# A change to a kernel

A Trainium2 kernel in raw Bass. Each change is traced through the code before it is run; then its result is given, and at the end why.

## The inputs

From the reference program:

~~~python
kernel_name = 'mk_gnn_preln_d2_gnn_r8_3ab9ff'
~~~

The reference program's inputs, by name, type and shape:

~~~text
x: float32 [12500, 64]
src: int32 [400000]
dst: int32 [400000]
edge_attr_64: float32 [400000, 64]
edge_weight: float32 [400000]
L0_gnn_W: float32 [64, 64]
L0_gnn_b: float32 [64]
L1_gnn_global_attr: float32 [512, 64]
L1_gnn_W1: float32 [192, 64]
L1_gnn_b1: float32 [64]
L1_gnn_W2: float32 [64, 64]
L1_gnn_b2: float32 [64]
L1_gnn_W3: float32 [64, 64]
L1_gnn_b3: float32 [64]
L1_gnn_g1: float32 [64]
L1_gnn_bt1: float32 [64]
L1_gnn_g2: float32 [64]
L1_gnn_bt2: float32 [64]
L1_gnn_g3: float32 [64]
L1_gnn_bt3: float32 [64]
~~~

## The kernel

This version passes the check below. Parts that the changes do not touch are left out, as marked.

~~~python
import concourse.bass as bass
from concourse import mybir
from contextlib import ExitStack
N = 12500
E = 400000
D = 64
P = 128
B = -(-N // P)
LAST = N - (B - 1) * P
NPAD = B * P
T = 25
CH = P * T
C = E // CH
G = 5
GT = T // G
K = GT
R = NPAD + P
NG = 7
GB = B // NG
GC = GB * D
GP = GB // 2
COLS = B // 2 * P
BAD = P - LAST
HALF = GC // 2
EPS = 1e-5
assert C * CH == E and C % 2 == 1 and B % (2 * NG) == 0 and T % K == 0
def gnn_kernel(nc, x, src, dst, ea, ew, w0, b0, gattr, w1, b1, w2, b2, w3, b3, g1, bt1, g2, bt2, g3, bt3, out):
    f32, bf16, i32 = mybir.dt.float32, mybir.dt.bfloat16, mybir.dt.int32
    ALU, ACT, AX = mybir.AluOpType, mybir.ActivationFunctionType, mybir.AxisListType
    ds = bass.ds
    src_v = src.rearrange("(c t) -> c t", t=T)
    dst_v = dst.rearrange("(c t) -> c t", t=T)
    ew_v = ew.rearrange("(c t) -> c t", t=T)
    ea_v = ea.rearrange("(c t) d -> c (t d)", t=T)
    dst_chunks = dst.rearrange("(c e) -> c e", e=CH)
    h_tab = nc.dram_tensor("h_tab", [P, B * D], f32).ap()
    h_rows = h_tab.rearrange("p (b d) -> (p b) d", d=D)
    sum_tab = nc.dram_tensor("sum_tab", [K * R, D], f32).ap()
    span_d = nc.dram_tensor("span_d", [C, 4], i32).ap()
    base_d = nc.dram_tensor("base_d", [C, 1], f32).ap()
    ctx = ExitStack()
    with ctx:
        def sb(name, shape, dt=f32):
            return ctx.enter_context(nc.sbuf_tensor(name, shape, dt))
        def sem(name):
            return ctx.enter_context(nc.semaphore(name))
        X = sb("X", [P, B * D])
        acc = sb("acc", [P, (B + 1) * D])
        Rl = sb("Rl", [P, COLS])
        rows_sb = sb("rows_sb", [P, 6 * T * D])
        by_parity = rows_sb[:, :].rearrange("p (k q n) -> p k q n", k=3, q=2)
        ea_s = by_parity[:, 0]
# ... lines 53 to 55 left out
        hrow = Rl[:, 0:2 * GC].rearrange("p (q n) -> p q n", q=2)
        src_i = sb("src_i", [P, 2, T], i32)
        dst_i = sb("dst_i", [P, 2, T], i32)
        ew_s = sb("ew_s", [P, 2, T])
# ... lines 60 to 86 left out
        pid_f = sb("pid_f", [P, 1])
        pmod_i = sb("pmod_i", [P, 1], i32)
        pmod_f = sb("pmod_f", [P, 1])
        kmod = sb("kmod", [P, 1])
        spare_row = sb("spare_row", [P, 1])
        ident = sb("ident", [P, P])
        ident_b = sb("ident_b", [P, P], bf16)
        fold = sb("fold", [P, P])
        before = sb("before", [P, P])
        sel_i = Rl[0:2 * T, 0:T * P].bitcast(i32)
        sel = sb("sel", [2 * T, T * P], bf16)
        pw_i = sb("pw_i", [P, 1], i32)
        pw_b = sb("pw_b", [P, 1], i32)
        pw_h = sb("pw_h", [P, 1], bf16)
        pw_f = pw_b[:, :].bitcast(f32)
        thr = sb("thr", [P, 1])
        dst_all = rows_sb[0:C, 0:CH].bitcast(i32)
        mm_i = sb("mm_i", [P, 2], i32)
        mm_f = sb("mm_f", [P, 1])
        mm_s = sb("mm_s", [P, 2], i32)
        span_f = sb("span_f", [P, 4])
        span_i = sb("span_i", [P, 4], i32)
        base_f = sb("base_f", [P, 1])
        spans = sb("spans", [1, C * 4], i32)
        bases = sb("bases", [P, C])
        Wd = sb("Wd", [P, 5, P])
        w1c = sb("w1c", [D, P])
        gcol = sb("gcol", [D, 1])
        brow = sb("brow", [P, D])
        vecs = sb("vecs", [P, 9])
        Ws = sb("Ws", [P, P])
        hg = sb("hg", [P, 2, GC])
        xc = sb("xc", [P, 2, GC])
        sq = sb("sq", [P, 2, GC])
        tsum = sb("tsum", [P, GC])
        ve = sb("ve", [P, GC])
        hT = sb("hT", [P, 2, GC])
        ln_s = sb("ln_s", [P, GB])
        ln_m = sb("ln_m", [P, GB])
        ln_v = sb("ln_v", [P, 2, GB])
        ln_r = sb("ln_r", [P, 2, GB])
        ln_q = sb("ln_q", [P, GB])
        eps_t = sb("eps_t", [P, 1])
        rc = sb("rc", [P, B])
        st = sb("st", [P, 16])
        bias = sb("bias", [P, 3])
        PS = ctx.enter_context(nc.psum_tensor("PS", [P, 8 * 512], f32))
        def bank(n, width, parts_n=P):
            return PS[0:parts_n, n * 512:n * 512 + width]
# ... lines 136 to 142 left out
        T_all = PS[:, 0:GC]
        V_ps = [PS[:, 1024 + j * 128:1024 + (j + 1) * 128] for j in range(GP)]
        V_all = PS[:, 1024:1024 + GC]
        Z_ps = [bank(4, HALF), bank(5, HALF)]
        small_ps = bank(6, 8)
        s_in = sem("inputs_loaded")
        s_w = sem("weights_loaded")
        s_da = sem("dst_loaded")
        s_zero = sem("zeros_ready")
        s_tabz = sem("tables_zeroed")
        s_iota = sem("iotas_ready")
        s_const = sem("constants_ready")
        s_sp = sem("spans_in_sbuf")
        s_spo = sem("spans_stored")
        s_spl = sem("spans_loaded")
        s_nw = sem("window_counts_ready")
        s_cum = sem("windows_summed")
        s_xc = sem("centred")
        s_sq = sem("squared")
        s_var = sem("variance_ready")
        s_std = sem("deviation_ready")
        s_h = sem("h_ready")
        s_hTp = sem("h_transposed")
        s_hTs = sem("h_transposed_in_sbuf")
        s_Hp = sem("h_table_product")
        s_Hs = sem("h_table_rows_in_sbuf")
        s_Ho = [sem("h_table_stored_even"), sem("h_table_stored_odd")]
        s_ldA = [sem("edges_loaded_even"), sem("edges_loaded_odd")]
        s_ldB = [sem("dst_weights_loaded_even"), sem("dst_weights_loaded_odd")]
# ... lines 172 to 186 left out
        s_sidx = sem("scatter_rows_ready")
        s_pace = sem("pool_passed_a_wait")
        s_free = sem("scatter_slots_free")
        s_g = [sem("gathered_even"), sem("gathered_odd")]
        s_tab = [sem(f"table_{k}_added") for k in range(K)]
# ... lines 192 to 211 left out
        s_wr = sem("next_weights_ready")
        s_b1 = sem("first_bias_ready")
        s_y = sem("normed_ready")
        s_yT = sem("normed_transposed")
        s_o = sem("out_rows_ready")
        s_out = [sem("out_stored_even"), sem("out_stored_odd")]
        block = ctx.enter_context(nc.Block())
        @block.sync
        def _(sp):
            sp.dma_start(dst_all, dst_chunks).then_inc(s_da, 16)
            sp.wait_ge(s_zero, 1)
            sp.dma_start(X[:, 0:(B - 1) * D].rearrange("p (b d) -> p b d", d=D),
                         x[0:(B - 1) * P, :].rearrange("(b p) d -> p b d", p=P)).then_inc(s_in, 16)
            sp.dma_start(X[0:LAST, (B - 1) * D:B * D], x[(B - 1) * P:N, :]).then_inc(s_in, 16)
            for n, w in enumerate((w0, w1[0:D, :], w1[D:2 * D, :], w2, w3)):
                for o in (0, D):
                    sp.dma_start(Wd[o:o + D, n, o:o + D], w).then_inc(s_w, 16)
            with nc.allow_non_contiguous_dma(reason="columns of 64 values"):
                for n, v in enumerate((b1, b2, b3, g1, g2, g3, bt1, bt2, bt3)):
                    for o in (0, D):
                        sp.dma_start(vecs[o:o + D, n:n + 1], v.rearrange("(d o) -> d o", o=1)).then_inc(s_w, 16)
                sp.dma_start(gcol[:, :], gattr[0:1, :].rearrange("o d -> d o")).then_inc(s_w, 16)
            for o in (0, D):
                sp.dma_start(w1c[:, o:o + D], w1[2 * D:3 * D, :]).then_inc(s_w, 16)
            sp.dma_start(brow[:, :], b0.rearrange("(o d) -> o d", o=1).broadcast_to([P, D])).then_inc(s_w, 16)
            def load_edges(c, q):
                rows = ds(c * P, P)
                sp.dma_start(src_i[:, q, :], src_v[rows, :]).then_inc(s_ldA[q], 16)
                sp.dma_start(ea_s[:, q, :], ea_v[rows, :]).then_inc(s_ldA[q], 16)
            def load_dst(c, q):
                rows = ds(c * P, P)
                sp.dma_start(dst_i[:, q, :], dst_v[rows, :]).then_inc(s_ldB[q], 16)
                sp.dma_start(ew_s[:, q, :], ew_v[rows, :]).then_inc(s_ldB[q], 16)
            sp.wait_ge(s_nw, 1)
            load_edges(0, 0)
            load_dst(0, 0)
            load_edges(1, 1)
            sp.wait_ge(s_sp, 1)
            sp.dma_start(span_d, span_i[0:C, :]).then_inc(s_spo, 16)
            sp.dma_start(base_d, base_f[0:C, :]).then_inc(s_spo, 16)
            sp.wait_ge(s_spo, 32)
            sp.dma_start(spans[:, :], span_d.rearrange("(o c) f -> o (c f)", o=1)).then_inc(s_spl, 16)
            with nc.allow_non_contiguous_dma(reason="one row for all partitions"):
                sp.dma_start(bases[:, :], base_d.rearrange("(o c) f -> o (c f)", o=1).broadcast_to([P, C])).then_inc(s_spl, 16)
            for i in range(NG):
                sp.wait_ge(s_Hs, i + 2)
                sp.dma_start(h_tab[:, i * GC:(i + 1) * GC], hrow[:, i % 2, :]).then_inc(s_Ho[i % 2], 16)
            def load_next(c, q):
                sp.wait_ge(s_sidx, c - 1)
                load_edges(c, q)
                sp.wait_ge(s_win, c)
                load_dst(c - 1, 1 - q)
            with sp.Fori(0, (C - 3) // 2) as i:
                load_next(2 * i + 2, 0)
                load_next(2 * i + 3, 1)
            load_next(C - 1, 0)
            sp.wait_ge(s_win, C)
            load_dst(C - 1, 0)
            for k in range(K):
                sp.wait_ge(s_tab[k], 16 * G * C)
            tabs = sum_tab.rearrange("(k r) d -> k (r d)", k=K)[:, 0:NPAD * D].rearrange("k (p b d) -> p k (b d)", p=P, b=B)
            def load_tables(i, q):
                for k in range(K):
                    sp.dma_start(tg[:, q, k, :], tabs[:, k, ds(i * GC, GC)]).then_inc(s_tg[q], 16)
            sp.wait_ge(s_win, C + 2)
            load_tables(0, 0)
# ... lines 278 to 286 left out
            for i in range(NG):
                sp.wait_ge(s_o, i + 1)
                rows = tg[:, i % 2, 0, :].rearrange("p (b d) -> p b d", d=D)
                nb = GB if i < NG - 1 else GB - 1
                sp.dma_start(o_v[:, i * GB:i * GB + nb, :], rows[:, 0:nb, :]).then_inc(s_out[i % 2], 16)
            sp.dma_start(out[(B - 1) * P:N, :], tg[0:LAST, (NG - 1) % 2, 0, GC - D:GC]).then_inc(s_out[(NG - 1) % 2], 16)
            sp.wait_ge(s_out[0], 16 * 5)
            sp.wait_ge(s_out[1], 16 * 3)
        @block.gpsimd
        def _(pool):
            nc.gpsimd.iota(iota_i[:, :], pattern=[[1, P]], base=0, channel_multiplier=0)
            nc.gpsimd.iota(pid_i[:, :], pattern=[[0, 1]], base=0, channel_multiplier=1)
            nc.gpsimd.iota(pw_i[:, :], pattern=[[0, 1]], base=190, channel_multiplier=-1)
            nc.gpsimd.iota(sel_i, pattern=[[1, T], [0, P]], base=0, channel_multiplier=0).then_inc(s_iota, 1)
            pool.wait_ge(s_zero, 1)
            for k in range(K):
                pool.dma_start(sum_tab[k * R:(k + 1) * R, :].rearrange("(p b) d -> p (b d)", p=P),
                               acc[:, :]).then_inc(s_tabz, 16)
            pool.wait_ge(s_tabz, 16 * K)
            def scatter(c, q, first=False):
                pool.wait_ge(s_sidx, c + 1)
                pool.wait_ge(s_Us, G * (c + 1) + 2)
                for t in range(T):
                    k, g = t % K, t // K
                    if not (first and g == 0):
                        pool.wait_ge(s_tab[k], 16 * (G * c + g))
                        pool.sem_inc(s_pace, 1)
                    pool.indirect_dma_start(
                        out=sum_tab, out_offset=bass.IndirectOffsetOnAxis(ap=sidx[:, q, t:t + 1], axis=0),
                        in_=ust[:, q, t * D:(t + 1) * D], in_offset=None,
                        element_offset=k * R * D, compute_op=ALU.add).then_inc(s_tab[k], 16)
                    if t == K - 1 and not first:
                        pool.sem_inc(s_free, 1)
            def gather(c, q):
                pool.wait_ge(s_gidx, c + 1)
                pool.wait_ge(s_win, c + 1)
                pool.sem_inc(s_pace, 1)
                for t in range(T):
                    pool.indirect_dma_start(
                        out=gat[:, q, t * D:(t + 1) * D], out_offset=None, in_=h_rows,
                        in_offset=bass.IndirectOffsetOnAxis(ap=gidx[:, q, t:t + 1], axis=0)).then_inc(s_g[q], 16)
            scatter(0, 0, first=True)
            pool.wait_ge(s_Ho[0], 16 * 4)
            pool.wait_ge(s_Ho[1], 16 * 3)
            gather(0, 0)
            with pool.Fori(0, (C - 1) // 2) as i:
                gather(2 * i + 1, 1)
                scatter(2 * i + 1, 1)
                gather(2 * i + 2, 0)
                scatter(2 * i + 2, 0)
        @block.scalar
        def _(act):
            act.wait_ge(s_const, 1)
            def square(n, q):
                act.wait_ge(s_xc, n + 1)
                nc.scalar.activation(sq[:, q, :], xc[:, q, :], ACT.Square).then_inc(s_sq, 1)
            def deviation(n, q):
                act.wait_ge(s_var, n + 1)
                nc.scalar.activation(ln_r[:, q, :], ln_v[:, q, :], ACT.Sqrt, bias=eps_t[:, :], scale=1.0 / D).then_inc(s_std, 1)
            def transposed_h(n):
                act.wait_ge(s_hTp, n + 1)
                nc.scalar.copy(hT[:, 0, :], T_all).then_inc(s_hTs, 1)
            def table_step(i, q):
                square(i + 1, 1 - q)
                deviation(i, q)
                transposed_h(i)
            square(0, 0)
            with act.Fori(0, (NG - 1) // 2) as i:
                table_step(2 * i, 0)
                table_step(2 * i + 1, 1)
            deviation(NG - 1, 0)
            transposed_h(NG - 1)
            def round_messages(c, q):
                for k in range(3):
                    act.wait_ge(s_md, 3 * c + k + 1)
                    nc.scalar.copy(msg_p[:, :, k, :], gat[:, q, :].rearrange("p (t d) -> p t d", d=D)).then_inc(s_mr, 1)
            def stage(c, q, loads):
                act.wait_ge(s_ldA[q], loads)
                for k in range(3):
                    if k:
                        act.wait_ge(s_ed, 2 * c + k)
                    nc.scalar.copy(ea_p[:, k, :], ea_s[:, q, :]).then_inc(s_er, 1)
                act.wait_ge(s_free, c + 1)
                for g in range(G):
                    b = (q + g) % 2
                    act.wait_ge(s_U, G * c + g + 3)
                    nc.scalar.copy(ust[:, q, g * GT * D:(g + 1) * GT * D], u_ps[b])
                    nc.scalar.copy(pw_s[:, g * GT:(g + 1) * GT], pw_ps[b]).then_inc(s_Us, 1)
            stage(0, 0, 32)
            stage(1, 1, 32)
            with act.Fori(0, (C - 3) // 2) as i:
                round_messages(2 * i, 0)
                stage(2 * i + 2, 0, 32 * i + 64)
                round_messages(2 * i + 1, 1)
                stage(2 * i + 3, 1, 32 * i + 64)
            round_messages(C - 3, 0)
            stage(C - 1, 0, 32 * ((C + 1) // 2))
            round_messages(C - 2, 1)
            round_messages(C - 1, 0)
            act.wait_ge(s_b1, 1)
            def first_layer(i):
                transposed_h(i + NG)
                act.wait_ge(s_vTp, i + 2)
                nc.scalar.copy(hT[:, 1, :], V_all).then_inc(s_vTs, 1)
                for h in range(2):
                    act.wait_ge(s_z, 2 * i + h + 1)
                    nc.scalar.activation(Rl[:, ds(i * GC + h * HALF, HALF)], Z_ps[h], ACT.Relu,
                                         bias=bias[:, 0:1]).then_inc(s_r, 1)
            square(NG, 0)
            with act.Fori(0, (NG - 1) // 2) as i:
# ... lines 397 to 402 left out
            for n in range(3):
                if n:
                    act.wait_ge(s_wr, n)
                    with act.Fori(0, NG) as i:
                        for h in range(2):
                            act.wait_ge(s_z, 2 * NG * n + 2 * i + h + 1)
                            nc.scalar.activation(Rl[:, ds(i * GC + h * HALF, HALF)], Z_ps[h], ACT.Relu,
                                                 bias=bias[:, n:n + 1]).then_inc(s_r, 1)
                act.wait_ge(s_mean, n + 1)
                nc.scalar.activation(acc[:, 0:COLS - BAD], Rl[:, 0:COLS - BAD], ACT.Square, bias=st[:, 2:3],
                                     accum_out=st[:, 3:4])
                nc.scalar.activation(acc[0:D, COLS - BAD:COLS], Rl[0:D, COLS - BAD:COLS], ACT.Square,
                                     bias=st[0:D, 2:3], accum_out=st[0:D, 4:5]).then_inc(s_dev, 1)
                act.wait_ge(s_vs, n + 1)
                nc.scalar.activation(st[:, 7:8], st[:, 6:7], ACT.Sqrt, bias=eps_t[:, :], scale=1.0 / N).then_inc(s_sd, 1)
        @block.vector
        def _(dve):
            V = nc.vector
            def fence():
                V.drain()
            def by_block(a):
                return a.rearrange("p (b d) -> p b d", d=D)
# ... lines 425 to 430 left out
            V.memset(eps_t[:, :], EPS)
            V.drain().then_inc(s_zero, 1)
            dve.wait_ge(s_iota, 1)
            V.tensor_copy(iota_f[:, :], iota_i[:, :])
# ... lines 435 to 453 left out
            V.tensor_scalar(sel[:, :], sel_i, kmod[0:2 * T, :], None, ALU.is_equal)
            V.drain().then_inc(s_const, 1)
            V.drain().then_inc(s_U, 2)
            V.drain().then_inc(s_Us, 2)
            V.drain().then_inc(s_M, 2)
            V.drain().then_inc(s_cm, 2)
            V.drain().then_inc(s_cu, 1)
            V.drain().then_inc(s_free, 2)
            V.drain().then_inc(s_Sm, G)
            V.drain().then_inc(s_acc, 1)
            V.drain().then_inc(s_win, 2)
            V.drain().then_inc(s_Hs, 1)
            V.drain().then_inc(s_vTp, 1)
            dve.wait_ge(s_da, 16)
            V.tensor_reduce(mm_i[0:C, 0:1], dst_all, AX.X, ALU.min)
            V.tensor_reduce(mm_i[0:C, 1:2], dst_all, AX.X, ALU.max)
            fence()
            V.tensor_single_scalar(mm_s[0:C, :], mm_i[0:C, :], 7, ALU.arith_shift_right)
            V.memset(span_f[0:C, 3:4], 0.0)
            fence()
            V.tensor_copy(span_f[0:C, 0:1], mm_s[0:C, 0:1])
            V.tensor_copy(mm_f[0:C, :], mm_s[0:C, 1:2])
            fence()
            V.scalar_tensor_tensor(out=span_f[0:C, 1:2], in0=mm_f[0:C, :], scalar=1.0, in1=span_f[0:C, 0:1],
                                   op0=ALU.add, op1=ALU.subtract)
            V.tensor_scalar(base_f[0:C, :], span_f[0:C, 0:1], float(P), None, ALU.mult)
            V.drain().then_inc(s_nw, 1)
            dve.wait_ge(s_w, 16 * 32)
            dve.wait_ge(s_cum, 1)
            V.tensor_copy(span_f[0:C, 2:3], small_ps[0:C, 0:1])
            V.tensor_tensor(bias[:, 0:1], small_ps[:, 1:2], vecs[:, 0:1], ALU.add).then_inc(s_b1, 1)
            fence()
            V.tensor_copy(span_i[0:C, :], span_f[0:C, :]).then_inc(s_sp, 1)
            def centre(i, q, second=False):
                xg = X[:, ds(i * GC, GC)]
                if second:
                    V.tensor_tensor(xg, xg, acc[:, ds(i * GC, GC)], ALU.add)
                    fence()
                V.tensor_reduce(ln_s[:, :], by_block(xg), AX.X, ALU.add)
                fence()
                V.tensor_scalar(ln_m[:, :], ln_s[:, :], 1.0 / D, None, ALU.mult)
                fence()
                V.tensor_tensor(by_block(xc[:, q, :]), by_block(xg), ln_m[:, :].unsqueeze(2).broadcast_to([P, GB, D]),
                                ALU.subtract).then_inc(s_xc, 1)
            def normalise(n, q):
                dve.wait_ge(s_sq, n + 1)
                V.tensor_reduce(ln_v[:, q, :], by_block(sq[:, q, :]), AX.X, ALU.add).then_inc(s_var, 1)
                dve.wait_ge(s_std, n + 1)
                V.reciprocal(ln_q[:, :], ln_r[:, q, :])
                fence()
                V.scalar_tensor_tensor(out=by_block(hg[:, q, :]), in0=by_block(xc[:, q, :]), scalar=0.0,
                                       in1=ln_q[:, :].unsqueeze(2).broadcast_to([P, GB, D]),
                                       op0=ALU.max, op1=ALU.mult).then_inc(s_h, 1)
            def table_rows(i):
                dve.wait_ge(s_Hp, i + 1)
                if i >= 2:
                    dve.wait_ge(s_Ho[i % 2], 16 * (i // 2))
                V.tensor_tensor(by_block(hrow[:, i % 2, :]), by_block(V_all),
                                brow[:, :].unsqueeze(1).broadcast_to([P, GB, D]), ALU.add).then_inc(s_Hs, 1)
            dve.wait_ge(s_in, 32)
            centre(0, 0)
            for i in range(NG):
                if i + 1 < NG:
                    centre(i + 1, (i + 1) % 2)
                normalise(i, i % 2)
                if i:
                    table_rows(i - 1)
            table_rows(NG - 1)
            def prepare(c, q, loads):
                dve.wait_ge(s_ldA[q], loads)
                V.tensor_single_scalar(hi_i[:, :], src_i[:, q, :], 7, ALU.arith_shift_right)
                V.tensor_single_scalar(lo_i[:, :], src_i[:, q, :], P - 1, ALU.bitwise_and)
                fence()
                V.tensor_copy(hi_f[:, :], hi_i[:, :])
                V.tensor_copy(lo_f[:, :], lo_i[:, :])
                fence()
                V.tensor_scalar(parts[:, 0:T], hi_f[:, :], float(P), None, ALU.mult)
                V.tensor_copy(parts[:, T:2 * T], lo_f[:, :])
                V.scalar_tensor_tensor(out=src_f[:, :], in0=hi_f[:, :], scalar=float(P), in1=lo_f[:, :],
                                       op0=ALU.mult, op1=ALU.add)
                V.scalar_tensor_tensor(out=row_f[:, :], in0=lo_f[:, :], scalar=float(B), in1=hi_f[:, :],
                                       op0=ALU.mult, op1=ALU.add)
                V.drain().then_inc(s_parts, 1)
                V.tensor_copy(gidx[:, q, :], row_f[:, :]).then_inc(s_gidx, 1)
                for k in range(2):
                    dve.wait_ge(s_er, 3 * c + k + 1)
                    V.tensor_tensor(ea_s[:, q, :], ea_s[:, q, :], ea_p[:, k, :], ALU.subtract).then_inc(s_ed, 1)
                dve.wait_ge(s_pT, c + 1)
                V.tensor_copy(partsT[:, :], ptT_ps[0:2 * T, :]).then_inc(s_pTs, 1)
                for g in range(G):
                    b = (q + g) % 2
                    n = G * c + g
                    dve.wait_ge(s_cm, n + 1)
                    tiles = slice(g * GT, (g + 1) * GT)
                    V.tensor_tensor(oh_lo[:, b, :].rearrange("p (t i) -> p t i", i=P),
                                    iota_b[:, :].unsqueeze(1).broadcast_to([P, GT, P]),
                                    lo_f[:, tiles].unsqueeze(2).broadcast_to([P, GT, P]), ALU.is_equal)
                    V.tensor_tensor(oh_hi[:, b, :].rearrange("p (t i) -> p t i", i=B),
                                    iota_b[:, 0:B].unsqueeze(1).broadcast_to([P, GT, B]),
                                    hi_f[:, tiles].unsqueeze(2).broadcast_to([P, GT, B]), ALU.is_equal).then_inc(s_oh, 1)
                    dve.wait_ge(s_bc, n + 1)
                    dve.wait_ge(s_U, n + 1)
                    V.tensor_tensor(Mt[:, b, :].rearrange("p (t i) -> p t i", i=P),
                                    bc_ps[b].rearrange("p (t i) -> p t i", i=P),
                                    src_f[:, g * GT:(g + 1) * GT].unsqueeze(2).broadcast_to([P, GT, P]),
                                    ALU.is_equal).then_inc(s_M, 1)
                dve.wait_ge(s_cm, G * (c + 1) + 2)
                V.tensor_tensor(cnt[:, :], cnt[:, :], cnt_ps, ALU.add).then_inc(s_cu, 1)
                dve.wait_ge(s_Us, G * (c + 1) + 2)
                V.tensor_scalar(flag[:, :], pw_s[:, :], thr[:, :], None, ALU.is_lt)
                V.tensor_scalar(row_f[:, :], row_f[:, :], spare_row[:, :], None, ALU.subtract)
                fence()
                V.tensor_tensor(row_f[:, :], row_f[:, :], flag[:, :], ALU.mult)
                fence()
                dve.wait_ge(s_free, c + 1)
                V.tensor_scalar(sidx[:, q, :], row_f[:, :], spare_row[:, :], None, ALU.add).then_inc(s_sidx, 1)
            def windows(c, q, pairs):
                dve.wait_ge(s_ldB[q], 32 * pairs)
                dve.wait_ge(s_g[q], 16 * T * pairs)
                rows = gat[:, q, :].rearrange("p (t d) -> p t d", d=D)
                V.tensor_tensor(rows, rows, ew_s[:, q, :].unsqueeze(2).broadcast_to([P, T, D]), ALU.mult).then_inc(s_md, 1)
                V.tensor_copy(drel[:, :], dst_i[:, q, :])
                fence()
                V.tensor_scalar(drel[:, :], drel[:, :], bases[:, ds(c, 1)], None, ALU.subtract)
                fence()
                for k in range(2):
                    dve.wait_ge(s_mr, 3 * c + k + 1)
                    V.tensor_tensor(rows, rows, msg_p[:, :, k, :], ALU.subtract).then_inc(s_md, 1)
                first = dve.value_load(spans[0:1, ds(4 * c, 1)], min_val=0, max_val=B - 1)
                count = dve.value_load(spans[0:1, ds(4 * c + 1, 1)], min_val=1, max_val=B)
                done = dve.value_load(spans[0:1, ds(4 * c + 2, 1)], min_val=0, max_val=B * C)
                with dve.Fori(0, count) as j:
                    for g in range(G):
                        dve.wait_ge(s_Sm, (done + j) * G + g + 1)
                        V.tensor_tensor(St[:, g, :].rearrange("p (t i) -> p t i", i=P),
                                        iota_b[:, :].unsqueeze(1).broadcast_to([P, GT, P]),
                                        drel[:, g * GT:(g + 1) * GT].unsqueeze(2).broadcast_to([P, GT, P]),
                                        ALU.is_equal).then_inc(s_S, 1)
                    dve.wait_ge(s_Sm, (done + j) * G + 2 * G)
                    V.tensor_scalar(drel[:, :], drel[:, :], float(P), None, ALU.subtract)
                    a = acc[:, ds(nc.s_assert_within(first + j, min_val=0, max_val=B - 1) * D, D)]
                    V.tensor_reduce(wsum[:, :], win_ps.rearrange("p (k d) -> p d k", k=3), AX.X, ALU.add).then_inc(s_acc, 1)
                    fence()
                    V.tensor_tensor(a, a, wsum[:, :], ALU.add)
                    fence()
                V.drain().then_inc(s_win, 1)
            dve.wait_ge(s_spl, 32)
            prepare(0, 0, 32)
            prepare(1, 1, 32)
            with dve.Fori(0, (C - 3) // 2) as i:
                windows(2 * i, 0, i + 1)
                prepare(2 * i + 2, 0, 32 * i + 64)
                windows(2 * i + 1, 1, i + 1)
                prepare(2 * i + 3, 1, 32 * i + 64)
            windows(C - 3, 0, (C - 1) // 2)
            prepare(C - 1, 0, 32 * ((C + 1) // 2))
# ... lines 610 to 614 left out
            def mean_edges(i, q, loads):
                dve.wait_ge(s_tg[q], 16 * K * loads)
                V.tensor_tensor(tsum[:, :], tg[:, q, 0, :], tg[:, q, 1, :], ALU.add)
                for k in range(2, K):
                    fence()
                    V.tensor_tensor(tsum[:, :], tsum[:, :], tg[:, q, k, :], ALU.add)
                fence()
                dve.wait_ge(s_vTp, i + 1)
                V.tensor_tensor(by_block(ve[:, :]), by_block(tsum[:, :]),
                                rc[:, ds(i * GB, GB)].unsqueeze(2).broadcast_to([P, GB, D]), ALU.mult).then_inc(s_v, 1)
            fence()
            centre(0, 0, second=True)
            with dve.Fori(0, (NG - 1) // 2) as i:
                for q in range(2):
                    n = 2 * i + q
                    centre(n + 1, 1 - q, second=True)
                    dve.wait_ge(s_hTp, NG + n - 1)
                    normalise(NG + n, q)
                    mean_edges(n, q, i + 1)
            normalise(2 * NG - 1, 0)
            mean_edges(NG - 1, 0, (NG + 1) // 2)
            for n in range(3):
                dve.wait_ge(s_r, 2 * NG * (n + 1))
                V.memset(Rl[D:P, COLS - BAD:COLS], 0.0)
                fence()
                V.tensor_reduce(st[:, 0:1], Rl[:, :], AX.X, ALU.add).then_inc(s_sum, 1)
                dve.wait_ge(s_tot, n + 1)
                V.tensor_scalar(st[:, 1:2], small_ps[:, 2:3], 1.0 / N, None, ALU.mult)
                V.tensor_scalar(st[:, 2:3], small_ps[:, 2:3], -1.0 / N, None, ALU.mult).then_inc(s_mean, 1)
                dve.wait_ge(s_dev, n + 1)
                V.tensor_tensor(st[:, 5:6], st[:, 3:4], st[:, 4:5], ALU.add).then_inc(s_vp, 1)
                dve.wait_ge(s_vt, n + 1)
                V.tensor_copy(st[:, 6:7], small_ps[:, 3:4]).then_inc(s_vs, 1)
                dve.wait_ge(s_sd, n + 1)
                V.reciprocal(st[:, 8:9], st[:, 7:8])
# ... lines 650 to 653 left out
                fence()
                V.tensor_tensor(st[:, 11:12], vecs[:, 6 + n:7 + n], st[:, 10:11], ALU.subtract).then_inc(s_bn, 1)
                if n < 2:
                    V.tensor_scalar(Ws[:, :], Wd[:, 3 + n, :], st[:, 9:10], None, ALU.mult)
                    dve.wait_ge(s_bp, n + 1)
                    V.tensor_tensor(bias[:, n + 1:n + 2], small_ps[:, 4:5], vecs[:, n + 1:n + 2], ALU.add).then_inc(s_wr, 1)
            fence()
            for i in range(NG):
                V.tensor_scalar(hg[:, i % 2, :], Rl[:, i * GC:(i + 1) * GC], st[:, 9:10], st[:, 11:12],
                                ALU.mult, ALU.add).then_inc(s_y, 1)
                dve.wait_ge(s_yT, i + 1)
                if i >= 2:
                    dve.wait_ge(s_out[i % 2], 16 * (i // 2))
                V.tensor_tensor(tg[:, i % 2, 0, :], X[:, i * GC:(i + 1) * GC], T_all, ALU.add).then_inc(s_o, 1)
        @block.tensor
        def _(pe):
            mm = nc.tensor.matmul
            pe.wait_ge(s_const, 1)
            pe.wait_ge(s_nw, 1)
            pe.wait_ge(s_w, 16 * 32)
            mm(small_ps[0:C, 0:1], before[0:C, 0:C], span_f[0:C, 1:2], start=True, stop=True)
            mm(small_ps[:, 1:2], w1c[:, :], gcol[:, :], start=True, stop=True).then_inc(s_cum, 1)
            def transpose_h(q):
                for j in range(GP):
                    last = nc.tensor.transpose(T_ps[j], hg[:, q, j * P:(j + 1) * P], ident[:, :])
                return last
            def table_product(i, q):
                pe.wait_ge(s_h, i + 1)
                transpose_h(q).then_inc(s_hTp, 1)
                pe.wait_ge(s_hTs, i + 1)
                pe.wait_ge(s_Hs, i + 1)
                for j in range(GP):
                    last = mm(V_ps[j], hT[:, 0, j * P:(j + 1) * P], Wd[:, 0, :], start=True, stop=True)
                last.then_inc(s_Hp, 1)
            with pe.Fori(0, (NG - 1) // 2) as i:
                table_product(2 * i, 0)
                table_product(2 * i + 1, 1)
            table_product(NG - 1, 0)
            def broadcast(c, q, g):
                b = (q + g) % 2
                pe.wait_ge(s_M, G * c + g + 1)
                for j in range(GT):
                    t = g * GT + j
                    last = mm(bc_ps[b][:, j * P:(j + 1) * P], sel[:, t * P:(t + 1) * P], partsT[:, :], start=True, stop=True)
                last.then_inc(s_bc, 1)
            def prepare(c, q):
                pe.wait_ge(s_parts, c + 1)
                pe.wait_ge(s_cu, c + 1)
                nc.tensor.transpose(ptT_ps, parts[:, :], ident_b[:, :]).then_inc(s_pT, 1)
                pe.wait_ge(s_pTs, c + 1)
                broadcast(c, q, 0)
                broadcast(c, q, 1)
                for g in range(G):
                    b = (q + g) % 2
                    n = G * c + g
                    pe.wait_ge(s_M, n + 3)
                    pe.wait_ge(s_Us, n + 1)
                    if g == 0:
                        pe.wait_ge(s_er, 3 * c + 3)
                    for j in range(GT):
                        t = g * GT + j
                        mask = Mt[:, b, j * P:(j + 1) * P]
                        for k in range(3):
                            mm(u_ps[b][:, j * D:(j + 1) * D], mask, ea_p[:, k, t * D:(t + 1) * D], start=(k == 0), stop=(k == 2))
                        last = mm(pw_ps[b][:, j:j + 1], mask, pw_h[:, :], start=True, stop=True)
                    last.then_inc(s_U, 1)
                    pe.wait_ge(s_oh, n + 1)
                    for j in range(GT):
                        t = g * GT + j
                        last = mm(cnt_ps, oh_lo[:, b, j * P:(j + 1) * P], oh_hi[:, b, j * B:(j + 1) * B],
                                  start=(t == 0), stop=(t == T - 1))
                    last.then_inc(s_cm, 1)
                    if g + 2 < G:
                        broadcast(c, q, g + 2)
            def windows(c, q):
                pe.wait_ge(s_mr, 3 * c + 3)
                count = pe.value_load(spans[0:1, ds(4 * c + 1, 1)], min_val=1, max_val=B)
                done = pe.value_load(spans[0:1, ds(4 * c + 2, 1)], min_val=0, max_val=B * C)
                with pe.Fori(0, count) as j:
                    pe.wait_ge(s_acc, done + j + 1)
                    for g in range(G):
                        pe.wait_ge(s_S, (done + j) * G + g + 1)
                        for t in range(GT):
                            e = g * GT + t
                            last = mm(win_ps, St[:, g, t * P:(t + 1) * P], msg_p[:, e, :, :],
                                      start=(e == 0), stop=(e == T - 1))
                        last.then_inc(s_Sm, 1)
            pe.wait_ge(s_spl, 32)
            prepare(0, 0)
            prepare(1, 1)
            with pe.Fori(0, (C - 3) // 2) as i:
                windows(2 * i, 0)
                prepare(2 * i + 2, 0)
                windows(2 * i + 1, 1)
                prepare(2 * i + 3, 1)
            windows(C - 3, 0)
            prepare(C - 1, 0)
            windows(C - 2, 1)
            windows(C - 1, 0)
            def first_layer(i, q):
                pe.wait_ge(s_h, NG + i + 1)
                transpose_h(q).then_inc(s_hTp, 1)
                pe.wait_ge(s_v, i + 1)
                for j in range(GP):
                    last = nc.tensor.transpose(V_ps[j], ve[:, j * P:(j + 1) * P], ident[:, :])
                last.then_inc(s_vTp, 1)
                pe.wait_ge(s_hTs, NG + i + 1)
                pe.wait_ge(s_vTs, i + 1)
                for h in range(2):
                    cols = slice(h * HALF, (h + 1) * HALF)
                    mm(Z_ps[h], Wd[:, 1, :], hT[:, 0, cols], start=True, stop=False)
                    mm(Z_ps[h], Wd[:, 2, :], hT[:, 1, cols], start=False, stop=True).then_inc(s_z, 1)
            with pe.Fori(0, (NG - 1) // 2) as i:
                first_layer(2 * i, 0)
                first_layer(2 * i + 1, 1)
            first_layer(NG - 1, 0)
            for n in range(3):
                if n:
                    pe.wait_ge(s_wr, n)
                    with pe.Fori(0, NG) as i:
                        for h in range(2):
                            pe.wait_ge(s_r, 2 * NG * n + 2 * i + h - 1)
                            mm(Z_ps[h], Ws[:, :], Rl[:, ds(i * GC + h * HALF, HALF)], start=True, stop=True).then_inc(s_z, 1)
                pe.wait_ge(s_sum, n + 1)
                mm(small_ps[:, 2:3], fold[:, :], st[:, 0:1], start=True, stop=True).then_inc(s_tot, 1)
                pe.wait_ge(s_vp, n + 1)
                mm(small_ps[:, 3:4], fold[:, :], st[:, 5:6], start=True, stop=True).then_inc(s_vt, 1)
                if n < 2:
                    pe.wait_ge(s_bn, n + 1)
                    mm(small_ps[:, 4:5], Wd[:, 3 + n, :], st[:, 11:12], start=True, stop=True).then_inc(s_bp, 1)
            for i in range(NG):
                pe.wait_ge(s_y, i + 1)
                transpose_h(i % 2).then_inc(s_yT, 1)
_INS = ["x", "src", "dst", "edge_attr_64", "edge_weight", "L0_gnn_W", "L0_gnn_b", "L1_gnn_global_attr",
        "L1_gnn_W1", "L1_gnn_b1", "L1_gnn_W2", "L1_gnn_b2", "L1_gnn_W3", "L1_gnn_b3",
        "L1_gnn_g1", "L1_gnn_bt1", "L1_gnn_g2", "L1_gnn_bt2", "L1_gnn_g3", "L1_gnn_bt3"]
def kernel(**inputs):
# ... lines 791 to 795 left out
    for name in _INS:
        a = np.ascontiguousarray(inputs[name])
        arrays[f"in_{name}"] = a
        args.append(nc.dram_tensor(f"in_{name}", a.shape, mybir.dt.from_np(a.dtype), kind="ExternalInput").ap())
    out = nc.dram_tensor("out_0", (N, D), mybir.dt.float32, kind="ExternalOutput").ap()
# ... lines 801 to 804 left out
~~~

## The check

Each version is built for the chip and then run in the instruction-level simulator with its race detector on. The run must end, and the outputs must be finite and agree with the reference within bounds. A version can fail by a data race, a semaphore race, a deadlock, NaN or inf, wrong values, a read of memory that it has not written, or a refusal by the build. The simulator fills memory that was never written with NaN and refuses most reads of bytes that still belong to an earlier tile. The race detector takes semaphore waits and drains, with what follows from them, as order. Queue order serves between TensorE's matmuls and transposes, except in the row-tile case below; on another engine it does not order a compute instruction's write after an earlier compute instruction's read, whatever the distance. It also counts as data races, when nothing orders them, two engines on one PSUM bank and 32-partition quadrant, reads included; two matmuls from different row tiles of one tiling mode into one bank and quadrant; and two Pool instructions in which different Q7 cores both read or both write the same 16 partitions, the cores being counted from each operand's start partition. A wait on an engine's compute instruction covers its earlier compute instructions. Most reads of SBUF or PSUM bytes last written under another tensor's name are refused, padding included.

## Change 1, to the kernel above

~~~diff
--- before.py
+++ after.py
@@ -93,14 +93,14 @@
         ident_b = sb("ident_b", [P, P], bf16)
         fold = sb("fold", [P, P])
         before = sb("before", [P, P])
-        sel_i = Rl[0:2 * T, 0:T * P].bitcast(i32)
+        sel_i = rows_sb[0:2 * T, 4 * T * D:4 * T * D + T * P].bitcast(i32)
         sel = sb("sel", [2 * T, T * P], bf16)
         pw_i = sb("pw_i", [P, 1], i32)
         pw_b = sb("pw_b", [P, 1], i32)
         pw_h = sb("pw_h", [P, 1], bf16)
         pw_f = pw_b[:, :].bitcast(f32)
         thr = sb("thr", [P, 1])
-        dst_all = rows_sb[0:C, 0:CH].bitcast(i32)
+        dst_all = rows_sb[0:C, 2 * T * D:2 * T * D + CH].bitcast(i32)
         mm_i = sb("mm_i", [P, 2], i32)
         mm_f = sb("mm_f", [P, 1])
         mm_s = sb("mm_s", [P, 2], i32)
@@ -149,7 +149,6 @@
         s_w = sem("weights_loaded")
         s_da = sem("dst_loaded")
         s_zero = sem("zeros_ready")
-        s_tabz = sem("tables_zeroed")
         s_iota = sem("iotas_ready")
         s_const = sem("constants_ready")
         s_sp = sem("spans_in_sbuf")
@@ -218,7 +217,16 @@
         block = ctx.enter_context(nc.Block())
         @block.sync
         def _(sp):
-            sp.dma_start(dst_all, dst_chunks).then_inc(s_da, 16)
+            def load_edges(c, q):
+                rows = ds(c * P, P)
+                sp.dma_start(src_i[:, q, :], src_v[rows, :]).then_inc(s_ldA[q], 16)
+                sp.dma_start(ea_s[:, q, :], ea_v[rows, :]).then_inc(s_ldA[q], 16)
+            def load_dst(c, q):
+                rows = ds(c * P, P)
+                sp.dma_start(dst_i[:, q, :], dst_v[rows, :]).then_inc(s_ldB[q], 16)
+                sp.dma_start(ew_s[:, q, :], ew_v[rows, :]).then_inc(s_ldB[q], 16)
+            load_edges(0, 0)
+            load_edges(1, 1)
             sp.wait_ge(s_zero, 1)
             sp.dma_start(X[:, 0:(B - 1) * D].rearrange("p (b d) -> p b d", d=D),
                          x[0:(B - 1) * P, :].rearrange("(b p) d -> p b d", p=P)).then_inc(s_in, 16)
@@ -234,18 +242,11 @@
             for o in (0, D):
                 sp.dma_start(w1c[:, o:o + D], w1[2 * D:3 * D, :]).then_inc(s_w, 16)
             sp.dma_start(brow[:, :], b0.rearrange("(o d) -> o d", o=1).broadcast_to([P, D])).then_inc(s_w, 16)
-            def load_edges(c, q):
-                rows = ds(c * P, P)
-                sp.dma_start(src_i[:, q, :], src_v[rows, :]).then_inc(s_ldA[q], 16)
-                sp.dma_start(ea_s[:, q, :], ea_v[rows, :]).then_inc(s_ldA[q], 16)
-            def load_dst(c, q):
-                rows = ds(c * P, P)
-                sp.dma_start(dst_i[:, q, :], dst_v[rows, :]).then_inc(s_ldB[q], 16)
-                sp.dma_start(ew_s[:, q, :], ew_v[rows, :]).then_inc(s_ldB[q], 16)
-            sp.wait_ge(s_nw, 1)
-            load_edges(0, 0)
+            sp.dma_start(dst_all, dst_chunks).then_inc(s_da, 16)
             load_dst(0, 0)
-            load_edges(1, 1)
+            for i in range(NG):
+                sp.wait_ge(s_Hs, i + 2)
+                sp.dma_start(h_tab[:, i * GC:(i + 1) * GC], hrow[:, i % 2, :]).then_inc(s_Ho[i % 2], 16)
             sp.wait_ge(s_sp, 1)
             sp.dma_start(span_d, span_i[0:C, :]).then_inc(s_spo, 16)
             sp.dma_start(base_d, base_f[0:C, :]).then_inc(s_spo, 16)
@@ -253,9 +254,6 @@
             sp.dma_start(spans[:, :], span_d.rearrange("(o c) f -> o (c f)", o=1)).then_inc(s_spl, 16)
             with nc.allow_non_contiguous_dma(reason="one row for all partitions"):
                 sp.dma_start(bases[:, :], base_d.rearrange("(o c) f -> o (c f)", o=1).broadcast_to([P, C])).then_inc(s_spl, 16)
-            for i in range(NG):
-                sp.wait_ge(s_Hs, i + 2)
-                sp.dma_start(h_tab[:, i * GC:(i + 1) * GC], hrow[:, i % 2, :]).then_inc(s_Ho[i % 2], 16)
             def load_next(c, q):
                 sp.wait_ge(s_sidx, c - 1)
                 load_edges(c, q)
@@ -268,7 +266,7 @@
             sp.wait_ge(s_win, C)
             load_dst(C - 1, 0)
             for k in range(K):
-                sp.wait_ge(s_tab[k], 16 * G * C)
+                sp.wait_ge(s_tab[k], 16 * G * C + 16)
             tabs = sum_tab.rearrange("(k r) d -> k (r d)", k=K)[:, 0:NPAD * D].rearrange("k (p b d) -> p k (b d)", p=P, b=B)
             def load_tables(i, q):
                 for k in range(K):
@@ -301,16 +299,14 @@
             pool.wait_ge(s_zero, 1)
             for k in range(K):
                 pool.dma_start(sum_tab[k * R:(k + 1) * R, :].rearrange("(p b) d -> p (b d)", p=P),
-                               acc[:, :]).then_inc(s_tabz, 16)
-            pool.wait_ge(s_tabz, 16 * K)
+                               acc[:, :]).then_inc(s_tab[k], 16)
             def scatter(c, q, first=False):
                 pool.wait_ge(s_sidx, c + 1)
                 pool.wait_ge(s_Us, G * (c + 1) + 2)
                 for t in range(T):
                     k, g = t % K, t // K
-                    if not (first and g == 0):
-                        pool.wait_ge(s_tab[k], 16 * (G * c + g))
-                        pool.sem_inc(s_pace, 1)
+                    pool.wait_ge(s_tab[k], 16 * (G * c + g) + 16)
+                    pool.sem_inc(s_pace, 1)
                     pool.indirect_dma_start(
                         out=sum_tab, out_offset=bass.IndirectOffsetOnAxis(ap=sidx[:, q, t:t + 1], axis=0),
                         in_=ust[:, q, t * D:(t + 1) * D], in_offset=None,
@@ -326,36 +322,21 @@
                         out=gat[:, q, t * D:(t + 1) * D], out_offset=None, in_=h_rows,
                         in_offset=bass.IndirectOffsetOnAxis(ap=gidx[:, q, t:t + 1], axis=0)).then_inc(s_g[q], 16)
             scatter(0, 0, first=True)
+            scatter(1, 1)
             pool.wait_ge(s_Ho[0], 16 * 4)
             pool.wait_ge(s_Ho[1], 16 * 3)
             gather(0, 0)
-            with pool.Fori(0, (C - 1) // 2) as i:
-                gather(2 * i + 1, 1)
-                scatter(2 * i + 1, 1)
+            gather(1, 1)
+            with pool.Fori(0, (C - 3) // 2) as i:
                 gather(2 * i + 2, 0)
                 scatter(2 * i + 2, 0)
+                gather(2 * i + 3, 1)
+                scatter(2 * i + 3, 1)
+            gather(C - 1, 0)
+            scatter(C - 1, 0)
         @block.scalar
         def _(act):
             act.wait_ge(s_const, 1)
-            def square(n, q):
-                act.wait_ge(s_xc, n + 1)
-                nc.scalar.activation(sq[:, q, :], xc[:, q, :], ACT.Square).then_inc(s_sq, 1)
-            def deviation(n, q):
-                act.wait_ge(s_var, n + 1)
-                nc.scalar.activation(ln_r[:, q, :], ln_v[:, q, :], ACT.Sqrt, bias=eps_t[:, :], scale=1.0 / D).then_inc(s_std, 1)
-            def transposed_h(n):
-                act.wait_ge(s_hTp, n + 1)
-                nc.scalar.copy(hT[:, 0, :], T_all).then_inc(s_hTs, 1)
-            def table_step(i, q):
-                square(i + 1, 1 - q)
-                deviation(i, q)
-                transposed_h(i)
-            square(0, 0)
-            with act.Fori(0, (NG - 1) // 2) as i:
-                table_step(2 * i, 0)
-                table_step(2 * i + 1, 1)
-            deviation(NG - 1, 0)
-            transposed_h(NG - 1)
             def round_messages(c, q):
                 for k in range(3):
                     act.wait_ge(s_md, 3 * c + k + 1)
@@ -372,8 +353,27 @@
                     act.wait_ge(s_U, G * c + g + 3)
                     nc.scalar.copy(ust[:, q, g * GT * D:(g + 1) * GT * D], u_ps[b])
                     nc.scalar.copy(pw_s[:, g * GT:(g + 1) * GT], pw_ps[b]).then_inc(s_Us, 1)
+            def square(n, q):
+                act.wait_ge(s_xc, n + 1)
+                nc.scalar.activation(sq[:, q, :], xc[:, q, :], ACT.Square).then_inc(s_sq, 1)
+            def deviation(n, q):
+                act.wait_ge(s_var, n + 1)
+                nc.scalar.activation(ln_r[:, q, :], ln_v[:, q, :], ACT.Sqrt, bias=eps_t[:, :], scale=1.0 / D).then_inc(s_std, 1)
+            def transposed_h(n):
+                act.wait_ge(s_hTp, n + 1)
+                nc.scalar.copy(hT[:, 0, :], T_all).then_inc(s_hTs, 1)
+            def table_step(i, q):
+                square(i + 1, 1 - q)
+                deviation(i, q)
+                transposed_h(i)
             stage(0, 0, 32)
             stage(1, 1, 32)
+            square(0, 0)
+            with act.Fori(0, (NG - 1) // 2) as i:
+                table_step(2 * i, 0)
+                table_step(2 * i + 1, 1)
+            deviation(NG - 1, 0)
+            transposed_h(NG - 1)
             with act.Fori(0, (C - 3) // 2) as i:
                 round_messages(2 * i, 0)
                 stage(2 * i + 2, 0, 32 * i + 64)
@@ -464,26 +464,6 @@
             V.drain().then_inc(s_win, 2)
             V.drain().then_inc(s_Hs, 1)
             V.drain().then_inc(s_vTp, 1)
-            dve.wait_ge(s_da, 16)
-            V.tensor_reduce(mm_i[0:C, 0:1], dst_all, AX.X, ALU.min)
-            V.tensor_reduce(mm_i[0:C, 1:2], dst_all, AX.X, ALU.max)
-            fence()
-            V.tensor_single_scalar(mm_s[0:C, :], mm_i[0:C, :], 7, ALU.arith_shift_right)
-            V.memset(span_f[0:C, 3:4], 0.0)
-            fence()
-            V.tensor_copy(span_f[0:C, 0:1], mm_s[0:C, 0:1])
-            V.tensor_copy(mm_f[0:C, :], mm_s[0:C, 1:2])
-            fence()
-            V.scalar_tensor_tensor(out=span_f[0:C, 1:2], in0=mm_f[0:C, :], scalar=1.0, in1=span_f[0:C, 0:1],
-                                   op0=ALU.add, op1=ALU.subtract)
-            V.tensor_scalar(base_f[0:C, :], span_f[0:C, 0:1], float(P), None, ALU.mult)
-            V.drain().then_inc(s_nw, 1)
-            dve.wait_ge(s_w, 16 * 32)
-            dve.wait_ge(s_cum, 1)
-            V.tensor_copy(span_f[0:C, 2:3], small_ps[0:C, 0:1])
-            V.tensor_tensor(bias[:, 0:1], small_ps[:, 1:2], vecs[:, 0:1], ALU.add).then_inc(s_b1, 1)
-            fence()
-            V.tensor_copy(span_i[0:C, :], span_f[0:C, :]).then_inc(s_sp, 1)
             def centre(i, q, second=False):
                 xg = X[:, ds(i * GC, GC)]
                 if second:
@@ -510,15 +490,6 @@
                     dve.wait_ge(s_Ho[i % 2], 16 * (i // 2))
                 V.tensor_tensor(by_block(hrow[:, i % 2, :]), by_block(V_all),
                                 brow[:, :].unsqueeze(1).broadcast_to([P, GB, D]), ALU.add).then_inc(s_Hs, 1)
-            dve.wait_ge(s_in, 32)
-            centre(0, 0)
-            for i in range(NG):
-                if i + 1 < NG:
-                    centre(i + 1, (i + 1) % 2)
-                normalise(i, i % 2)
-                if i:
-                    table_rows(i - 1)
-            table_rows(NG - 1)
             def prepare(c, q, loads):
                 dve.wait_ge(s_ldA[q], loads)
                 V.tensor_single_scalar(hi_i[:, :], src_i[:, q, :], 7, ALU.arith_shift_right)
@@ -597,9 +568,38 @@
                     V.tensor_tensor(a, a, wsum[:, :], ALU.add)
                     fence()
                 V.drain().then_inc(s_win, 1)
-            dve.wait_ge(s_spl, 32)
             prepare(0, 0, 32)
             prepare(1, 1, 32)
+            dve.wait_ge(s_in, 32)
+            centre(0, 0)
+            for i in range(NG):
+                if i + 1 < NG:
+                    centre(i + 1, (i + 1) % 2)
+                normalise(i, i % 2)
+                if i:
+                    table_rows(i - 1)
+            table_rows(NG - 1)
+            dve.wait_ge(s_da, 16)
+            V.tensor_reduce(mm_i[0:C, 0:1], dst_all, AX.X, ALU.min)
+            V.tensor_reduce(mm_i[0:C, 1:2], dst_all, AX.X, ALU.max)
+            fence()
+            V.tensor_single_scalar(mm_s[0:C, :], mm_i[0:C, :], 7, ALU.arith_shift_right)
+            V.memset(span_f[0:C, 3:4], 0.0)
+            fence()
+            V.tensor_copy(span_f[0:C, 0:1], mm_s[0:C, 0:1])
+            V.tensor_copy(mm_f[0:C, :], mm_s[0:C, 1:2])
+            fence()
+            V.scalar_tensor_tensor(out=span_f[0:C, 1:2], in0=mm_f[0:C, :], scalar=1.0, in1=span_f[0:C, 0:1],
+                                   op0=ALU.add, op1=ALU.subtract)
+            V.tensor_scalar(base_f[0:C, :], span_f[0:C, 0:1], float(P), None, ALU.mult)
+            V.drain().then_inc(s_nw, 1)
+            dve.wait_ge(s_w, 16 * 32)
+            dve.wait_ge(s_cum, 1)
+            V.tensor_copy(span_f[0:C, 2:3], small_ps[0:C, 0:1])
+            V.tensor_tensor(bias[:, 0:1], small_ps[:, 1:2], vecs[:, 0:1], ALU.add).then_inc(s_b1, 1)
+            fence()
+            V.tensor_copy(span_i[0:C, :], span_f[0:C, :]).then_inc(s_sp, 1)
+            dve.wait_ge(s_spl, 32)
             with dve.Fori(0, (C - 3) // 2) as i:
                 windows(2 * i, 0, i + 1)
                 prepare(2 * i + 2, 0, 32 * i + 64)
@@ -669,10 +669,6 @@
         def _(pe):
             mm = nc.tensor.matmul
             pe.wait_ge(s_const, 1)
-            pe.wait_ge(s_nw, 1)
-            pe.wait_ge(s_w, 16 * 32)
-            mm(small_ps[0:C, 0:1], before[0:C, 0:C], span_f[0:C, 1:2], start=True, stop=True)
-            mm(small_ps[:, 1:2], w1c[:, :], gcol[:, :], start=True, stop=True).then_inc(s_cum, 1)
             def transpose_h(q):
                 for j in range(GP):
                     last = nc.tensor.transpose(T_ps[j], hg[:, q, j * P:(j + 1) * P], ident[:, :])
@@ -685,10 +681,6 @@
                 for j in range(GP):
                     last = mm(V_ps[j], hT[:, 0, j * P:(j + 1) * P], Wd[:, 0, :], start=True, stop=True)
                 last.then_inc(s_Hp, 1)
-            with pe.Fori(0, (NG - 1) // 2) as i:
-                table_product(2 * i, 0)
-                table_product(2 * i + 1, 1)
-            table_product(NG - 1, 0)
             def broadcast(c, q, g):
                 b = (q + g) % 2
                 pe.wait_ge(s_M, G * c + g + 1)
@@ -738,9 +730,17 @@
                             last = mm(win_ps, St[:, g, t * P:(t + 1) * P], msg_p[:, e, :, :],
                                       start=(e == 0), stop=(e == T - 1))
                         last.then_inc(s_Sm, 1)
-            pe.wait_ge(s_spl, 32)
             prepare(0, 0)
             prepare(1, 1)
+            pe.wait_ge(s_w, 16 * 32)
+            with pe.Fori(0, (NG - 1) // 2) as i:
+                table_product(2 * i, 0)
+                table_product(2 * i + 1, 1)
+            table_product(NG - 1, 0)
+            pe.wait_ge(s_nw, 1)
+            mm(small_ps[0:C, 0:1], before[0:C, 0:C], span_f[0:C, 1:2], start=True, stop=True)
+            mm(small_ps[:, 1:2], w1c[:, :], gcol[:, :], start=True, stop=True).then_inc(s_cum, 1)
+            pe.wait_ge(s_spl, 32)
             with pe.Fori(0, (C - 3) // 2) as i:
                 windows(2 * i, 0)
                 prepare(2 * i + 2, 0)
~~~

### Trace

1. The diff, in order.
- `sel_i` moves from `Rl[0:50, 0:3200]` to `rows_sb[0:50, 6400:9600]`.
- `dst_all` moves from `rows_sb[0:125, 0:3200]` to columns 3200:6400.
- `s_tabz` is removed.
- SP: `load_edges(0,0)` and `load_edges(1,1)` come first, before `s_zero`. The `dst_all` load comes after the weights, then `load_dst(0,0)`. The wait on `s_nw` is gone. The h_tab stores come before the span stores.
- SP's final waits become `16*G*C + 16`.
- Pool: zeroing DMAs increment `s_tab[k]`, and scatter waits gain +16. `scatter(1,1)` runs before the table waits. `gather(0,0)` and `gather(1,1)` follow, then the loop over 2.. and the tail.
- Act: stages 0 and 1 run before the table steps.
- DVE: prepares 0 and 1, then the table, then the span computation, then the `s_spl` wait.
- PE: prepares 0 and 1, then the table, then the two small matmuls, then `s_spl`.

2. Numbers: B=98, C=125, CH=3200, T*D=1600, NG=7, GC=896. `rows_sb` has 9600 columns, cut as k=3, q=2, n=1600. `ea_s` is k=0, columns 0:3200. New `dst_all` is exactly the k=1 third (3200:6400), new `sel_i` exactly the k=2 third (6400:9600). Both fit. The lines naming the other two thirds (53 to 55) are left out. The three-way split, with `gat` and `ust` both indexed `[:, q, t*D...]` at 1600 columns per q, fits those two.

3. Does `load_edges` at the start overwrite anything? Columns 0:3200 now belong to `ea_s`; iota writes 6400:9600. The first reads wait `s_ldA[q]` 32, which is two DMAs of 16. Nothing wrong there.

4. Does `sel_i` still live when its new bytes are used? Pool's iota writes it and increments `s_iota`; DVE reads it into `sel` and then drains into `s_const`. Act waits `s_const` before any `ust` write. Gathers come later still, behind `s_gidx`. Closed by `act.wait_ge(s_const, 1)` and by the gidx chain.

5. Semaphore values for the tables. Zeroing gives `s_tab[k]`=16. scatter(0) g=0 waits 16, g=4 waits 80. scatter(1) g=0 waits 96, which is 16+5*16. Last chunk c=124, g=4: 16*624+16=10000, and the end is 10016, matching SP. The waits of chunk 0, g=0, t=0..4 cover all five zeroing DMAs before gathers feed `windows`, so the DMA reads of `acc` precede the DVE additions to it. The counts agree.

6. Can the early prepares stall? Prepare c=0 on DVE needs `s_er` 1 and 2 (Act stage 0), `s_pT`, `s_cm`, and `s_Us` up to 7. Act needs `s_free` 1 (preset 2) and `s_U` 3..7, preset 2 plus PE's five. For c=1: `s_free` 2, `s_U` up to 12, `s_Us` 12. For c=2, `s_free` must be 3: scatter(1,1) increments it once, and it waits only `s_sidx` 2 and `s_Us` 12. Gathers 0 and 1 need `s_win` 1 and 2, preset 2. Gather 2 needs 3, after windows 0. windows(0) needs `s_g[0]` 400, from gather(0,0), and `s_ldB[0]` 32. SP's `load_next(2)` needs `s_sidx` 1 and `s_win` 2; `load_next(3)` needs `s_sidx` 2 and `s_win` 3. Every wait has a producer that can go.

7. PSUM between prepare and table. PE `table_product(0)` writes banks 0 and 1 after `s_h` 1. DVE increments that only after `prepare(1,1)`, which waited `s_Us` 12 (Act's last read of the chunk) and made its own PSUM reads before. Afterwards, DVE's last `V_all` read precedes its drain into `s_nw`, on which PE waits. Act's last T_all copy is covered by `s_hTs`. The bank list for the message tiles is left out, but these chains cover the visible transitions. `small_ps` is read by DVE before `s_sp`, hence before `s_spl` on PE.

8. `dst_all` itself. Writer: SP's `dma_start(dst_all, dst_chunks).then_inc(s_da, 16)`. Readers: the two `V.tensor_reduce(mm_i..., dst_all, ...)` calls, now after `table_rows(NG - 1)`. Question: what keeps the next owner of columns 3200:6400 away until the reads finish? The passing code had `sp.wait_ge(s_nw, 1)` before `load_edges`, guarding the old columns. That wait is removed and no other engine but PE waits for `s_nw`.

9. Take the third as `gat`. gather(0,0) writes columns 3200:4800 on all partitions. Its waits are `s_Ho[0]` 64, `s_Ho[1]` 48, `s_gidx` 1 and `s_win` 1. `s_win` is already 2 from the preset drain, and `s_gidx` 1 comes from prepare 0, long before the reductions. `s_Ho` is complete once the seven h_tab stores land. The last store waits `s_Hs` 8, incremented by table_rows(6), which is the DVE instruction group just before `dve.wait_ge(s_da, 16)` and the reductions. Nothing after that increment is covered by it. Pool's scatters wait `s_sidx` 1 and 2, also earlier. So no chain runs from the reductions to the gather's writes. gather(1,1), at 4800:6400, has only `s_gidx` 2 and `s_win` 2: same state.

10. Could the DMA write of `dst_all` at least be ordered before the gather? SP issues it earlier than the h_tab stores, but the Trainium skill's page on DMA says transfers are not ordered by issue or queue and only the completion semaphore gives order. `s_da` is waited on only by DVE, after its last signal that Pool observes. `s_da` does not order the write pair.

11. If instead the left-out lines make the third `ust`, Act's copies in stages 0 and 1 write it with waits on `s_ldA`, `s_U` and `s_free` only, while the `dst_all` DMA and reductions are unordered with them. Either naming leaves a conflict.

12. Would real timing hide it? Two reductions of 3200 elements at about one per cycle at 0.96 GHz take over 6 µs, while the last h_tab store is a few µs. Pool may still be in scatter(1,1), which could delay the gather, but that is no edge: its completion does not depend on the reductions. The detector counts waits and drains, not distance in time.

13. Weighing. Counts, presets and the deadlock chains hold. The missing order between the `dst_all` reads and the first gathers is present on every schedule as an absent edge. Wrong spans would follow only if the overlap really happened. The forecast is a data race on `rows_sb` columns 3200:6400, between gather(0,0) or gather(1,1) and the `dst_all` accesses.

Verdict before the run: it fails with a data race (chance of passing: 6 in 100).

### Result

The version failed with a data race.

~~~text
RaceCondition: Single-core race (core 0)
WRITE(rows_sb) without proper synchronization with prior op READ(rows_sb) which is DVE instruction #140, but this WRITE is only synchronized with DVE instructions through #138. The current op is SDMA packets on SWDGE queue 0 (qPoolDynamic) engines 0,1,2,3,4,5,6,7,8,9,10,11,12,13,14,15 (#55 on engine 0).
Prior Instruction I-2083 : DVE TensorReduce out=[dt.int32@mm_i_set+1:[[2, 125], [1, 1]]] in=[dt.int32@rows_sb_set+3200:[[9600, 125], [1, 3200]]] op=AluOpType.max axis=AxisListType.X 
Current Instruction I-556 :  PL DMACopy out=[dt.float32@rows_sb_set+3200:[[9600, 128], [1, 64]]] in=[dt.float32@h_tab_set:[[64, 12544], [1, 64]], dt.int32@gidx_set:[[50, 128], [1, 1]], R[Pool_last_index_554]] queue=qPoolDynamic mode=Copy oob_is_err=True cce_op=AluOpType.bypass single_packet=False ant_dge_precooked=False  update:S[gathered_even]+=16
~~~

## Trying a fix

Step 9 found it: the DMACopy writing `rows_sb` from 3200 is `gather(0, 0)`, and the unguarded reader is the `max` reduction, DVE #140, beyond the covered #138. The gathers must wait for `s_nw`, raised after both reductions; Pool waits just before them, leaving both early scatters free.

~~~diff
--- before.py
+++ after.py
@@ -326,4 +326,5 @@
             pool.wait_ge(s_Ho[0], 16 * 4)
             pool.wait_ge(s_Ho[1], 16 * 3)
+            pool.wait_ge(s_nw, 1)
             gather(0, 0)
             gather(1, 1)
~~~

The drain that raises `s_nw` follows both reductions, and these follow the wait on `s_da`, so the `dst_all` load and its reads precede both gathers. No deadlock: DVE reaches that drain without any gather, and the early prepares use preset counts of `s_free`. No count changes. The remaining risk is a second fault in the windows phase or in left-out aliases; the printed chains there look closed, so it weighs little. Chance of passing: 88 in 100.

The patched version passed the check.

The pass confirms that ordering the gathers after the `s_nw` drain removes the reported race and exposes no second fault; the patched version was not run on a chip. The patch cures the fault. It gives up any overlap of the first gathers with the reductions. By the code, an SP wait for `s_nw` before the last h_tab store would carry the order through `s_Ho[0]`, but hold that store as well (not run).

## Why change 1 failed

The deciding rule, from the check, is that semaphore waits and drains, with what follows from them, give order. In the passing kernel `dst_all` lay in the columns that `ea_s` uses, and `sp.wait_ge(s_nw, 1)` before `load_edges(0, 0)` held back the write that followed the reads. A chip would be exposed too: the code has no wait from the reductions to the gather, and the Trainium skill's page "Trainium Architecture — The Big Picture" says that the engines run in parallel and synchronize only through semaphores. Whether the overlap occurs depends on timing (not run).

The trace in hindsight. The forecast was right. Step 9 decided it. Step 6 is false in "it waits only `s_sidx` 2 and `s_Us` 12": `scatter(1, 1)` also waits `s_tab[k]` at 96 before `s_free` rises; that count is reachable. Step 7 is incomplete: `table_product` also writes `V_ps`, columns 1024:1920, in banks 2 and 3. Steps 2 and 9 guessed the left-out `gat` view, and the result confirms it; step 11's alternative falls away. Step 11's list of waits with "only" is also false, since `stage` waits for `s_ed` too. So is its claim that the reductions are unordered with those copies: `prepare(1, 1)` waits for `s_Us` 12, raised after them, before DVE reaches the reductions. Under that naming only the `dst_all` load would be left unordered with the copies. Step 10's pair, the `dst_all` load against the gather, is not in the report, which names only the read; the patched version orders it through `s_da` as well, because DVE waits `s_da` before the `s_nw` drain that Pool awaits.

To carry over. When staging data moves into a buffer that another engine's DMA fills later, and its reads move later in the queue, check that the fill waits for a signal raised after the last staging read, not for one raised just before it.
